# A change to a kernel

A Trainium2 kernel in raw Bass. Each change is traced through the code before it is run; then its result is given, and at the end why.

## The inputs

From the reference program:

~~~python
kernel_name = 'mk_cond_resid_d1_seqx_r2_44c137'
~~~

The reference program's inputs, by name, type and shape:

~~~text
x: float32 [8, 512, 512]
cond_64: float32 [8, 64]
L0_cond_wt: float32 [8, 512]
L0_cond_wg: float32 [8, 64]
L0_cond_w_gate: float32 [8, 512, 256]
L0_cond_w_up: float32 [8, 512, 256]
L0_cond_w_down: float32 [8, 256, 512]
L0_cond_sw_gate: float32 [512, 512]
L0_cond_sw_up: float32 [512, 512]
L0_cond_sw_down: float32 [512, 512]
~~~

## The kernel

This version passes the check below. Parts that the changes do not touch are left out, as marked.

~~~python
import concourse.bass as bass
from concourse import mybir
from contextlib import ExitStack
P = 128
T, H, NE, M, SM, G = 4096, 512, 8, 256, 512, 64
KH = H // P
KM = M // P
KS = SM // P
TOPK = 2
GT = 512
NG = T // GT
TPG = GT // P
NC = T // P
EARLY = 3
U = 4
TILES = T * TOPK // P + NE - 1
TURNS = -(-TILES // U)
LAST = TILES - (TURNS - 1) * U
SLOPE = 0.01
SG, SU, SD, FIRST_E = 0, 1, 2, 3
CHUNKS = FIRST_E + 2 * NE
GU_PART = KH * 2 * M
DN_PART = KM * H
E_SIZE = 2 * (GU_PART + DN_PART)
def gu(e):
    return FIRST_E + 2 * e
def dn(e):
    return FIRST_E + 2 * e + 1
FIRST_SUM = dn(5) + 1
MEASURE_A = [[gu(0)], [], [gu(2)], [gu(3)], [], [gu(7)], [], [], [], [], [], []]
MEASURE_B = [[dn(0)], [gu(1), dn(1)], [dn(2)], [], [dn(6)], [dn(7)], [], [], [], [], [], []]
MEASURE_DOWN = [[dn(3), gu(4), dn(4), gu(5), dn(5)], [], []]
HIGH_A = [[], [SD], [], [], [], [], [dn(0)], [dn(1)], [gu(4)], [], [dn(5)], [dn(6)]]
HIGH_B = [[], [], [], [], [], [gu(0)], [gu(1)], [gu(2)], [dn(4)], [gu(5)], [gu(6)], []]
HIGH_DOWN = [[], [dn(2), gu(3), dn(3)], [gu(7), dn(7)]]
LOW_A = [[], [SD], [], [], [], [], [], [], [], [], [], []]
LOW_B = [[], [], [], [], [], [], [gu(0), dn(0)], [gu(1)], [dn(3), gu(4)], [dn(4), gu(5)], [dn(5), gu(6)], [dn(6)]]
LOW_DOWN = [[], [dn(1), gu(2), dn(2), gu(3)], [gu(7), dn(7)]]
BEHIND_MEASURED = {gu(0): gu(5), dn(0): dn(5), gu(1): gu(7), dn(1): dn(7)}
BEHIND_SPLIT = {dn(2): dn(0), gu(3): gu(1), dn(3): dn(1), gu(4): gu(2), dn(4): dn(2), dn(5): dn(3), gu(6): gu(4),
                dn(6): dn(4), gu(7): gu(5), dn(7): dn(5)}
def split_count(n):
    return n + 1
C_ID, C_TRI, C_IOTA, C_REV, C_SCAN, C_TOK, C_W = 0, 128, 256, 384, 392, 648, 680
def moe_kernel(nc, x, xT, wtT, wgT, condT, w_gate, w_up, w_down, sw_gate, sw_up, sw_down, consts, out):
    F32, F32R, F16, BF16, I32 = (mybir.dt.float32, mybir.dt.float32r, mybir.dt.float16, mybir.dt.bfloat16,
                                 mybir.dt.int32)
    ALU, ACT, AX = mybir.AluOpType, mybir.ActivationFunctionType, mybir.AxisListType
    xT_v = xT.rearrange("(k p) t -> p k t", p=P)
    wtT_v = wtT.rearrange("(k p) e -> p k e", p=P)
    ctx = ExitStack()
    with ctx:
        def sb(name, shape, dt=F32):
            return ctx.enter_context(nc.sbuf_tensor(name, shape, dt))
        def under(name, shape, dt):
            with nc.sbuf_tensor(name, shape, dt) as t:
                return t
        def sem(name):
            return ctx.enter_context(nc.semaphore(name))
        def sems(name, n):
            return [sem(f"{name}{i}") for i in range(n)]
        WIDE = EARLY
        AHEAD = U - 1
        assert U == KH
        YW = 2 * TPG
        YB = 4
        slot_rows = nc.dram_tensor("slot_rows", (TILES * P, H), F32, kind="Internal").ap()
        ht_late = under("ht_late", [P, 2, KS, GT], F32R)
        wexp = sb("wexp", [P, NE * E_SIZE // 2])
        wexp16 = wexp[:, :].bitcast(F16)
        swgu = sb("swgu", [P, 2, 2, KH, SM], F16)
        swd = sb("swd", [P, 2, KS, H], F32R)
        def gu_part(e, part):
            at = e * E_SIZE + part * GU_PART
            return wexp16[:, at:at + GU_PART]
        def dn_part(e, part):
            at = e * E_SIZE + 2 * GU_PART + part * DN_PART
            return wexp16[:, at:at + DN_PART]
        cst = sb("cst", [P, C_W])
        tri = sb("tri", [P, P], BF16)
        ones = sb("ones", [P, P], BF16)
        wt_sb = sb("wt_sb", [P, KH, NE])
# ... lines 83 to 93 left out
        tok_h = sb("tok_h", [P, NC], F16)
        squares = sb("squares", [P, CHUNKS + 1])
        sq_all = sb("sq_all", [P, CHUNKS + 1])
        half_exp = sb("half_exp", [P, CHUNKS + 1], I32)
        scale = sb("scale", [P, CHUNKS + 1])
        inv = sb("inv", [P, CHUNKS + 1])
        x_squares = sb("x_squares", [P, NG])
        inv_sh = sb("inv_sh", [P, 2])
# ... lines 102 to 108 left out
        X = CHUNKS
        acc = sb("acc", [P, EARLY * TPG, H])
# ... lines 111 to 124 left out
        x_piece = htx[:, 2560:3072]
# ... lines 126 to 134 left out
        def flat(v):
            return v.rearrange("p c h -> p (c h)")
        def stage(n):
            if n < 2:
                return flat(acc[:, n * TPG:(n + 1) * TPG, :])
            spare = hot_t[:, 4096 + 2 * hw:4096 + 2 * hw + GU_PART]
            left, right = area2[:, 0:DN_PART], area2[:, DN_PART:2 * DN_PART]
            if n >= FIRST_E and n == dn((n - FIRST_E) // 2):
                return right if (n - FIRST_E) // 2 % 2 else left
            return {SD: area1[:, :], gu(0): flat(acc[:, TPG:2 * TPG, :]), gu(1): area1[:, :], gu(2): spare, gu(3): area1[:, :],
                    gu(4): spare, gu(5): flat(xa), gu(6): spare, gu(7): flat(xa)}[n]
        def measured(n):
            e = (n - FIRST_E) // 2
            if n == gu(5):
                return flat(acc[:, TPG:2 * TPG, :])
            if n == gu(7):
                return area1[:, :]
            if n == dn(5):
                return area2[:, 0:DN_PART]
            if n == dn(7):
                return area2[:, DN_PART:2 * DN_PART]
            at = (e % 3) * (E_SIZE // 2)
            return hot_t[:, at + GU_PART:at + GU_PART + DN_PART] if n == dn(e) else hot_t[:, at:at + GU_PART]
        def x_router(g):
            at = 5 * E_SIZE // 2 + (g - 4) * KH * GT
            return (flat(xa), xb[:, :], htx[:, 0:2048], htx[:, 2048:4096])[g] if g < 4 else wexp[:, at:at + KH * GT]
        def early(g):
            return isinstance(g, int) and g < EARLY
        scr = wexp[:, 4 * E_SIZE // 2:5 * E_SIZE // 2]
        hot_t = wexp[:, 5 * E_SIZE // 2:]
# ... lines 165 to 167 left out
                 for k in range(TOPK)]
        iota_t = hot_t[:, 4096 + 2 * hw:4096 + 2 * hw + GU_PART].bitcast(F16).rearrange("p (r c) -> p r c", c=NC)
        dump = [scr[:, k * 1024:(k + 1) * 1024].bitcast(BF16) for k in range(2)]
        def s3(i):
            return scr[:, i * 256:(i + 1) * 256].rearrange("p (c e) -> p c e", e=NE)
        logit, prob, keep, eq = s3(0), s3(1), s3(2), s3(3)
        hot1, hot2, rank, tmp = s3(4), s3(5), s3(6), s3(7)
        cnt_ec = scr[:, 2048:2304].rearrange("p (e c) -> p e c", e=NE)
        cum_ec = scr[:, 2304:2560].rearrange("p (e c) -> p e c", e=NE)
        small = scr[:, 2560:2880].rearrange("p (n c) -> p n c", n=10)
        etmp = scr[:, 2880:2920].rearrange("p (n e) -> p n e", n=5)
        eint = scr[:, 2920:2928].bitcast(I32)
        row_i = scr[:, 2944:3072].bitcast(I32).rearrange("p (n c) -> p n c", n=2 * TOPK)
        member = sb("member", [P, NC, NE], BF16)
        tile_cmp = sb("tile_cmp", [P, TILES, NE])
        bank = [ctx.enter_context(nc.psum_tensor(f"bank{i}", [P, 512], F32)) for i in range(8)]
        ps_g, ps_u, ps_p = bank[0:2], bank[2:4], bank[4:8]
        ps_gu, ps_y = bank[0:4], bank[4:8]
        ps_lt, ps_bias, ps_log, ps_rank, ps_cnt, ps_map = bank[6:8], bank[4], bank[5], bank[7], bank[6], bank[4]
        wt_in, cst_in = sem("wt_in"), sem("cst_in")
        xt_in = sems("xt_in", NG)
        xa_in = sem("xa_in")
        x1_in = sems("x1_in", KH)
        ch_in, ms_in = sems("ch_in", CHUNKS), sems("ms_in", CHUNKS)
        x_added = sem("x_added")
        cast = sem("cast")
        bias_mm, bias_ok = sem("bias_mm"), sem("bias_ok")
        lt_mm, lt_ok, log_tr = sem("lt_mm"), sem("lt_ok"), sem("log_tr")
        r_step = sem("r_step")
        exp_in, exp_ok = sem("exp_in"), sem("exp_ok")
        member_ok, rank_mm, tokens_ok, route_ok = sem("member_ok"), sem("rank_mm"), sem("tokens_ok"), sem("route_ok")
        iota_ok, hots_ok = sem("iota_ok"), sem("hots_ok")
        counts_ok, rows_ok, map_mm, map_ok = sem("counts_ok"), sem("rows_ok"), sem("map_mm"), sem("map_ok")
        xsq_act, xsq_dve, xsum_ok, xall_ok, xscale_ok = sem("xsq_act"), sem("xsq_dve"), sem("xsum_ok"), sem("xall_ok"), sem("xscale_ok")
        sq_ok, all_ok, scale_ok, hi_ok, lo_ok = sem("sq_ok"), sem("all_ok"), sem("scale_ok"), sem("hi_ok"), sem("lo_ok")
        xhi_ok, xlo_ok = sem("xhi_ok"), sem("xlo_ok")
        gu_mm, gs_ok, lg_ok, h_ok, hhi_ok, hlo_ok = (sem("gu_mm"), sem("gs_ok"), sem("lg_ok"), sem("h_ok"),
                                                     sem("hhi_ok"), sem("hlo_ok"))
        p_mm, p_ok = sem("p_mm"), sem("p_ok")
        eidx_ok, xg_in, xp_in = sem("eidx_ok"), sems("xg_in", 2), sem("xp_in")
        x_go, h_go = sem("x_go"), sem("h_go")
        xts_in, hts_in = sems("xts_in", U), sems("hts_in", U)
        exhi_ok, exlo_ok, eg_mm, eg_ok, elg_ok, eh_ok = (sem("exhi_ok"), sem("exlo_ok"), sem("eg_mm"),
# ... lines 211 to 221 left out
        def chunk_loads(n, st):
            if n < FIRST_E:
                v = st.rearrange("p (k n) -> p k n", k=KH)
                return [(v, (sw_gate, sw_up, sw_down)[n].rearrange("(k p) n -> p k n", p=P))]
            e = (n - FIRST_E) // 2
            if (n - FIRST_E) % 2:
                return [(st[:, 0:DN_PART].rearrange("p (k n) -> p k n", k=KM), w_down[e].rearrange("(k p) n -> p k n", p=P))]
            v = st.rearrange("p (k n) -> p k n", k=KH)
            return [(v[:, :, 0:M], w_gate[e].rearrange("(k p) n -> p k n", p=P)),
                    (v[:, :, M:2 * M], w_up[e].rearrange("(k p) n -> p k n", p=P))]
        def chunk_arrived(n):
            return 16 if n < FIRST_E or n == dn((n - FIRST_E) // 2) else 32
        def chunk_parts(n):
            st = stage(n)
            if n in (SG, SU):
                return st, swgu[:, n, 0].rearrange("p k n -> p (k n)"), swgu[:, n, 1].rearrange("p k n -> p (k n)")
            if n == SD:
                return st, swd[:, 0].rearrange("p k n -> p (k n)"), swd[:, 1].rearrange("p k n -> p (k n)")
            e = (n - FIRST_E) // 2
            if (n - FIRST_E) % 2:
                return st[:, 0:DN_PART], dn_part(e, 0), dn_part(e, 1)
            return st, gu_part(e, 0), gu_part(e, 1)
        @block.sync
        def _(sp):
            def load_chunk(n):
# ... lines 247 to 253 left out
                if n == gu(5):
                    sp.wait_ge(xhi_ok, EARLY * KH)
                    sp.wait_ge(xlo_ok, EARLY * KH)
                for dst, src in chunk_loads(n, stage(n)):
                    sp.dma_start(dst, src).then_inc(ch_in[n], 16)
# ... lines 259 to 273 left out
            def load_x(g):
                sp.wait_ge(xhi_ok, g * KH)
                sp.wait_ge(xlo_ok, g * KH)
                sp.dma_start(xa, xT_v[:, :, g * GT:(g + 1) * GT]).then_inc(xa_in, 16)
            sp.dma_start(wt_sb[:, :, :], wtT_v).then_inc(wt_in, 16)
            for j, g in enumerate(order):
                if j == 0:
                    for k in range(KH):
                        sp.dma_start(x_router(g)[:, k * GT:(k + 1) * GT], xT_v[:, k, g * GT:(g + 1) * GT]).then_inc(x1_in[k], 16)
                else:
                    sp.dma_start(x_router(g).rearrange("p (k t) -> p k t", k=KH), xT_v[:, :, g * GT:(g + 1) * GT]
                                 ).then_inc(xt_in[g], 16)
# ... lines 286 to 294 left out
            for e in range(NE):
                load_to_measure(gu(e))
                load_to_measure(dn(e))
                if e == 2:
                    load_x(1)
            for n in (gu(0), dn(0), gu(1), dn(1)):
                load_chunk(n)
            load_x(2)
            for n in range(gu(2), CHUNKS):
                load_chunk(n)
            def store_y(i, b):
                sp.wait_ge(ey_ok, i + 1)
                sp.dma_start(slot_rows[bass.ds(i * P, P), :], ysb[:, b, :]).then_inc(y_out[b], 16)
            def turn_x(i, b, first):
                sp.wait_ge(exlo_ok, i + 1)
                if first and b >= 2:
                    sp.wait_ge(p_mm, EARLY * TPG)
                sp.sem_inc(x_go, 1)
                sp.dma_start_transpose(xts[b], xrow[:, b % 2, :, :].rearrange("p s h -> p (s h)")).then_inc(xts_in[b], 16)
            def turn_h(i, b):
                sp.wait_ge(ehlo_ok, i + 1)
                sp.sem_inc(h_go, 1)
                sp.dma_start_transpose(hts[:, b, :, :], hrow[:, b % 2, :, :].rearrange("p s m -> p (s m)")).then_inc(hts_in[b], 16)
            def load_piece(k):
                if k:
                    sp.wait_ge(xlo_ok, EARLY * KH + k)
                sp.dma_start(x_piece, xT_v[:, k, EARLY * GT:(EARLY + 1) * GT]).then_inc(xp_in, 16)
            def turn(j, last=False):
                static = isinstance(j, int)
                for b in range(LAST if last else U):
                    i = j * U + b
                    if not (static and i < AHEAD):
                        store_y(i - AHEAD, (b - AHEAD) % U)
                    if not last:
                        turn_x(i + AHEAD, (b + AHEAD) % U, static and i + AHEAD < U)
                    turn_h(i, b)
                    if static and U <= i < U + 2 * KH and i % 2 == 0:
                        load_piece((i - U) // 2)
            turn_x(0, 0, True)
            turn_x(1, 1, True)
            turn_x(2, 2, True)
            for j in range(TURNS - 1):
                turn(j)
            turn(TURNS - 1, last=True)
            for i in range(TILES - AHEAD, TILES):
                store_y(i, i % U)
            def late(g, first=False, last=False, first_old=None, q0=None):
                for t in range(TPG):
                    if not first:
                        sp.wait_ge(z_out[t], g * 16 - 16 * EARLY)
                    if first and t == 0:
                        sp.wait_ge(exlo_ok, TILES)
                    if first and t == TPG // 2:
                        sp.wait_ge(ey_mm, TILES)
                    sp.dma_start(z[:, t, :], x[bass.ds((g * TPG + t) * P, P), :]).then_inc(z_in[t], 16)
                if not last:
                    sp.wait_ge(xhi_ok, g * KH + KH)
                    sp.wait_ge(xlo_ok, g * KH + KH)
                    sp.dma_start(xa_late, xT_v[:, :, bass.ds(g * GT + GT, GT)]).then_inc(xa_in, 16)
                if first_old is not None:
                    for o in range(TPG):
                        sp.wait_ge(comb_ok, q0 + 2 * (o + 1))
                        sp.dma_start(out[bass.ds((first_old + o) * P, P), :], acc[:, bass.ds(first_old + o, 1), :]
                                     .rearrange("p o h -> p (o h)")).then_inc(old_out, 16)
                for t in range(TPG):
                    sp.wait_ge(p_ok, g * TPG + (t + 1))
                    sp.dma_start(out[bass.ds((g * TPG + t) * P, P), :], z[:, t, :]).then_inc(z_out[t], 16)
            late(EARLY, first=True, first_old=0, q0=0)
            with sp.Fori(EARLY + 1, EARLY + WIDE) as g:
                late(g, first_old=g * TPG - TPG * EARLY, q0=g * YW - YW * EARLY)
            late(NG - 2)
            late(NG - 1, last=True)
            for t in range(TPG):
                sp.wait_ge(z_out[t], 16 * (NG - EARLY))
            sp.wait_ge(old_out, 16 * EARLY * TPG)
        @block.gpsimd
        def _(pool):
            def all_sum(n):
                pool.wait_ge(sq_ok, n + 1)
                nc.gpsimd.partition_all_reduce(sq_all[:, n:n + 1], squares[:, n:n + 1], P, bass.bass_isa.ReduceOp.add).then_inc(all_ok, 1)
            for n in (SG, SU):
                all_sum(n)
            pool.wait_ge(xsum_ok, 1)
            nc.gpsimd.partition_all_reduce(sq_all[:, X:X + 1], squares[:, X:X + 1], P, bass.bass_isa.ReduceOp.add).then_inc(xall_ok, 1)
            def sums(a, b):
                pool.wait_ge(sq_ok, b - 1)
                nc.gpsimd.partition_all_reduce(sq_all[:, a:b], squares[:, a:b], P, bass.bass_isa.ReduceOp.add).then_inc(all_ok, 1)
            def add_x(t):
                pool.wait_ge(p_ok, t + 1)
                nc.gpsimd.dma_start(acc[:, t, :], x[t * P:(t + 1) * P, :], accum_op=ALU.add).then_inc(x_added, 16)
            def index_x(i, b):
                nc.gpsimd.tensor_copy(idx_e[:, b:b + 1], slot_tok[:, bass.ds(i, 1)]).then_inc(eidx_ok, 1)
            def gather_x(b):
                nc.gpsimd.indirect_dma_start(out=xg[:, b % 2, :], out_offset=None, in_=x,
                                             in_offset=bass.IndirectOffsetOnAxis(ap=idx_e[:, b:b + 1], axis=0)
                                             ).then_inc(xg_in[b % 2], 16)
            def turn_x(i, b):
                pool.wait_ge(exlo_ok, i - 1)
                pool.wait_ge(eidx_ok, i + 1)
                index_x(i + 1, (b + 1) % U)
                gather_x(b)
            sums(FIRST_E, FIRST_SUM)
            sums(FIRST_SUM, CHUNKS)
            for t in range(2 * TPG):
                add_x(t)
            pool.wait_ge(map_ok, 1)
            index_x(0, 0)
            pool.wait_ge(hi_ok, split_count(gu(3)))
            pool.wait_ge(lo_ok, split_count(gu(3)))
            for b in range(2):
                pool.wait_ge(eidx_ok, b + 1)
                index_x(b + 1, b + 1)
                gather_x(b)
            for b in range(2, U):
                turn_x(b, b)
                add_x(2 * TPG + 2 * b - 4)
                add_x(2 * TPG + 2 * b - 3)
            with pool.Fori(1, TURNS - 1) as j:
                for b in range(U):
                    turn_x(j * U + b, b)
            for b in range(LAST - 1):
                turn_x(TILES - LAST + b, b)
            pool.wait_ge(exlo_ok, TILES - 2)
            pool.wait_ge(eidx_ok, TILES)
            gather_x(LAST - 1)
            def index_y(c, b):
                nc.gpsimd.tensor_copy(idx_c[:, b, :], pos[:, :, bass.ds(c, 1)].rearrange("p k o -> p (k o)")).then_inc(cidx_ok, 1)
            def gather_y(n, b):
                for k in range(TOPK):
                    nc.gpsimd.indirect_dma_start(out=yg[:, b, k, :], out_offset=None, in_=slot_rows,
                                                 in_offset=bass.IndirectOffsetOnAxis(ap=idx_c[:, n:n + 1, k:k + 1]
                                                                                     .rearrange("p n k -> p (n k)"), axis=0)
                                                 ).then_inc(yg_in[b], 16)
            def turn_y(q, n, c_next):
                if not isinstance(q, int) or q >= YB:
                    pool.wait_ge(comb_ok, q - (YB - 1))
                pool.wait_ge(cidx_ok, q + 1)
                index_y(c_next, (n + 1) % YW)
                gather_y(n, n % YB)
            def wide_order(g, old):
                return [c for t in range(TPG) for c in (g * TPG + t, old + t)] + [g * TPG + TPG]
            index_y(EARLY * TPG, 0)
            for b in range(U):
                pool.wait_ge(y_out[b], 16 * (TURNS - (b >= LAST)))
            tiles = wide_order(EARLY, 0)
            for n in range(YW):
                turn_y(n, n, tiles[n + 1])
            with pool.Fori(EARLY + 1, EARLY + WIDE) as g:
                tiles = wide_order(g, g * TPG - TPG * EARLY)
                for n in range(YW):
                    turn_y(g * YW + (n - YW * EARLY), n, tiles[n + 1])
            q0 = YW * WIDE
            for q in range(q0, NC - 1):
                turn_y(q, q % YW, (EARLY + WIDE) * TPG + q - q0 + 1)
            pool.wait_ge(comb_ok, NC - YB)
            pool.wait_ge(cidx_ok, NC)
            gather_y((NC - 1) % YW, (NC - 1) % YB)
        @block.scalar
        def _(act):
            A, C = nc.scalar.activation, ACT.Copy
            def square(n):
                act.wait_ge(ch_in[n], chunk_arrived(n))
                v, high, _ = chunk_parts(n)
                A(high.bitcast(BF16), v, ACT.Square, accum_out=squares[:, n:n + 1]).then_inc(sq_ok, 1)
            def measure(n):
                act.wait_ge(ms_in[n], chunk_arrived(n))
                A(measured(n), measured(n), ACT.Square, accum_out=squares[:, n:n + 1]).then_inc(sq_ok, 1)
            def high(n):
# ... lines 463 to 466 left out
                else:
# ... lines 468 to 473 left out
                    if n == gu(7):
                        act.wait_ge(lo_ok, split_count(gu(6)))
                    act.wait_ge(scale_ok, n + 1 if n < FIRST_E else 3 if n < FIRST_SUM else 4)
                    A(hi, v, C, scale=scale[:, n:n + 1]).then_inc(hi_ok, 1)
            def rows_out(g):
                if g == 1:
                    act.wait_ge(lo_ok, split_count(gu(0)))
                if g == 2:
                    act.wait_ge(lo_ok, split_count(gu(7)))
                for t in range(TPG):
                    act.wait_ge(p_mm, g * TPG + t + 1)
                    A(acc[:, g * TPG + t, :], ps_p[t][:, :], C).then_inc(p_ok, 1)
            for j in range(1, NG, 2):
                act.wait_ge(xt_in[order[j]], 16)
# ... lines 488 to 500 left out
            def x_high(g):
                src, dst = (xa, xhl_early) if early(g) else (xa_late, xhl_late)
                if isinstance(g, int) and g == 0:
                    act.wait_ge(xscale_ok, 1)
                    act.wait_ge(lt_mm, order.index(1) + 1)
                else:
                    act.wait_ge(xa_in, g * 16 if early(g) else g * 16 - 16)
                    act.wait_ge(gu_mm, g * KS)
                for k in range(KH):
                    A(dst[:, 0, k, :], src[:, k, :], C, scale=scale[:, X:X + 1]).then_inc(xhi_ok, 1)
            def shared_gate(s, b, first=False):
                act.wait_ge(gu_mm, s + 1)
                if not first:
                    act.wait_ge(hlo_ok, s - 1)
                A(gs[:, b, :], ps_g[b][:, :], C, scale=inv_sh[:, 0:1]).then_inc(gs_ok, 1)
            def h_high(s, m, ht):
                act.wait_ge(h_ok, s + 1)
                A(ht[:, 0, m, :], gs[:, m % 2, :], C).then_inc(hhi_ok, 1)
            def x_high_e(i, b, arrived, turned=None):
                act.wait_ge(xg_in[b % 2], arrived)
                if turned is not None:
                    act.wait_ge(xts_in[(b - 2) % U], turned)
                A(xrow[:, b % 2, 0, :], xg[:, b % 2, :], C, scale=scale[:, X:X + 1]).then_inc(exhi_ok, 1)
# ... lines 524 to 526 left out
            for g in range(EARLY):
                for m in range(KS):
# ... lines 529 to 541 left out
                    if s == 2:
                        act.wait_ge(sq_ok, dn(2))
                        A(iota_t, cst[:, C_IOTA:C_IOTA + P].unsqueeze(2).to_broadcast([P, P, NC]), C)
                        A(tok_h[:, :], cst[:, C_TOK:C_TOK + NC], C).then_inc(iota_ok, 1)
# ... lines 546 to 556 left out
            def gate_out(i, b, first=False):
                act.wait_ge(eg_mm, i + 1)
                if not first:
                    act.wait_ge(hsq_ok, i - 1)
                A(ge[:, b % 2, :], ps_gu[b][:, 0:M], C, scale=inv_gu[:, bass.ds(i, 1)]).then_inc(eg_ok, 1)
            def h_square(i, b):
                act.wait_ge(eh_ok, i + 1)
                A(ge[:, b % 2, :], he[:, b % 2, :], ACT.Square, accum_out=h_sq[:, b:b + 1]).then_inc(hsq_ok, 1)
            def h_high_e(i, b, turned=None):
                act.wait_ge(hscale_ok, i + 1)
                if turned is not None:
                    act.wait_ge(hts_in[(b - 2) % U], turned)
                A(hrow[:, b % 2, 0, :], he[:, b % 2, :], C, scale=h_scale[:, b:b + 1]).then_inc(ehhi_ok, 1)
            def y_rows(i, b, stored=None):
                act.wait_ge(ey_mm, i + 1)
                if stored is not None:
                    act.wait_ge(y_out[b], stored)
                A(ysb[:, b, :], ps_y[b][:, :], C, scale=y_scale[:, b:b + 1]).then_inc(ey_ok, 1)
            def turn(j, last=False):
                static = isinstance(j, int)
                for b in range(LAST if last else U):
                    i = j * U + b
                    gate_out(i, b, first=static and i < 2)
                    if not last:
                        x_high_e(i + AHEAD, (b + AHEAD) % U, j * 32 + 16 * ((b + AHEAD) // 2 + 1),
                                 j * 16 + 16 * ((b + AHEAD - 2) // U + 1))
                    h_square(i, b)
                    if b >= AHEAD:
                        y_rows(i - AHEAD, b - AHEAD, None if static and j == 0 else j * 16)
                    elif not (static and j == 0):
                        y_rows(i - AHEAD, b - AHEAD + U, None if static and j == 1 else j * 16 - 16)
                    if b >= 2:
                        h_high_e(i, b, j * 16 + 16)
                    else:
                        h_high_e(i, b, None if static and j == 0 else j * 16)
                    if static and U <= i < U + 2 * KH and i % 2:
                        k = (i - U) // 2
                        act.wait_ge(xp_in, 16 * (k + 1))
                        A(xhl_late[:, 0, k, :], x_piece, C, scale=scale[:, X:X + 1]).then_inc(xhi_ok, 1)
            act.wait_ge(tiles_ok, 1)
            x_high_e(2, 2, 32, 16)
# ... lines 598 to 617 left out
        def _(dve):
            step = [0]
            def then(ins):
                step[0] += 1
                ins.then_inc(r_step, 1)
                dve.wait_ge(r_step, step[0])
            def bc(v):
                return v.unsqueeze(2).to_broadcast([P, NC, NE])
            V = nc.vector
            TWO23 = float(1 << 23)
            def power(sq, ex, sc, iv):
                then(V.tensor_scalar(ex, sq.bitcast(I32), 24, None, ALU.logical_shift_right))
                V.tensor_scalar(sc.bitcast(I32), ex, -TWO23, 204 * TWO23, ALU.mult, ALU.add)
                return V.tensor_scalar(iv.bitcast(I32), ex, TWO23, 50 * TWO23, ALU.mult, ALU.add)
            def chunk_scale(n):
                dve.wait_ge(all_ok, n + 1)
                c = slice(n, n + 1)
                power(sq_all[:, c], half_exp[:, c], scale[:, c], inv[:, c]).then_inc(scale_ok, 1)
            def chunk_low(n):
                v, hi, lo = chunk_parts(n)
                dve.wait_ge(hi_ok, split_count(n))
                if n == SD:
                    V.tensor_tensor(lo, v, hi, ALU.subtract).then_inc(lo_ok, 1)
                else:
                    V.scalar_tensor_tensor(lo, v, scale[:, n:n + 1], hi, ALU.mult, ALU.subtract).then_inc(lo_ok, 1)
            def chunk_scales(a, b, sums):
                dve.wait_ge(all_ok, sums)
                c = slice(a, b)
                power(sq_all[:, c], half_exp[:, c], scale[:, c], inv[:, c]).then_inc(scale_ok, 1)
            def x_scale():
                dve.wait_ge(xsq_act, NG // 2)
                dve.wait_ge(xsq_dve, NG // 2)
                V.tensor_reduce(squares[:, X:X + 1], x_squares[:, :], AX.X, ALU.add).then_inc(xsum_ok, 1)
                dve.wait_ge(xall_ok, 1)
                then(power(sq_all[:, X:X + 1], half_exp[:, X:X + 1], scale[:, X:X + 1], inv[:, X:X + 1]))
                V.tensor_scalar(inv_sh[:, 0:2], inv[:, SG:SU + 1], inv[:, X:X + 1], None, ALU.mult).then_inc(xscale_ok, 1)
            for j, g in enumerate(order):
# ... lines 655 to 663 left out
                if j == 0:
                    dve.wait_ge(bias_mm, 1)
                    V.tensor_copy(bias_sb[:, :], ps_bias[0:NE, 0:NG]).then_inc(bias_ok, 1)
                    dve.wait_ge(bias_ok, 1)
                if j == NG - 1:
# ... lines 669 to 672 left out
                V.tensor_scalar(lt[:, j % 2, :], ps_lt[j % 2][0:NE, :], bias_sb[:, g:g + 1], 0.5,
                                ALU.add, ALU.mult).then_inc(lt_ok, 1)
                if j == 1:
                    chunk_scale(SG)
# ... lines 677 to 681 left out
            def x_low(g):
                src, dst = (xa, xhl_early) if early(g) else (xa_late, xhl_late)
                for k in range(KH):
                    dve.wait_ge(xhi_ok, g * KH + (k + 1))
                    V.scalar_tensor_tensor(dst[:, 1, k, :], src[:, k, :], scale[:, X:X + 1], dst[:, 0, k, :],
                                           ALU.mult, ALU.subtract).then_inc(xlo_ok, 1)
            mx, den, m1, m2, r1, r2, wsum = (small[:, i] for i in range(7))
            x_low(0)
# ... lines 690 to 703 left out
            def second_choice():
                then(V.scalar_tensor_tensor(keep, hot1, -2.0, prob, ALU.mult, ALU.add))
                then(V.tensor_reduce(m2, keep, AX.X, ALU.max))
                then(V.tensor_tensor(eq, keep, bc(m2), ALU.is_equal))
                then(V.tensor_tensor(eq, eq, rev, ALU.mult))
                then(V.tensor_reduce(r2, eq, AX.X, ALU.max))
                then(V.tensor_tensor(hot2, rev, bc(r2), ALU.is_equal))
                V.tensor_tensor(member[:, :, :], hot1, hot2, ALU.add).then_inc(member_ok, 1)
            end = etmp[:, 2]
            def weights():
                then(V.tensor_tensor(wsum, m1, m2, ALU.add))
                then(V.tensor_scalar(wsum, wsum, 1e-20, None, ALU.add))
                then(V.reciprocal(wsum, wsum))
                V.tensor_tensor(wts[:, 0, :], m1, wsum, ALU.mult)
                V.tensor_tensor(wts[:, 1, :], m2, wsum, ALU.mult)
            def counts():
                dve.wait_ge(rank_mm, 1)
                V.tensor_copy(rank, ps_rank[:, 0:NC * NE].rearrange("p (c e) -> p c e", e=NE))
                V.tensor_copy(cnt_ec, ps_cnt[:, 0:NC * NE].rearrange("p (c e) -> p e c", e=NE)).then_inc(counts_ok, 1)
                dve.wait_ge(counts_ok, 1)
            def positions():
                cnt_f = cnt_ec.rearrange("p e c -> p (e c)")
                cum_f = cum_ec.rearrange("p e c -> p (e c)")
                then(V.tensor_tensor_scan(cum_f, cst[:, C_SCAN:C_SCAN + NE * NC], cnt_f, 0.0, ALU.mult, ALU.add))
                then(V.tensor_tensor(cnt_ec, cum_ec, cnt_ec, ALU.subtract))
                then(V.tensor_tensor(rank, rank, cnt_ec.rearrange("p e c -> p c e"), ALU.add))
            def tiles_of_experts():
                tot, tiles, _, base, one = (etmp[:, i] for i in range(5))
                then(V.tensor_scalar(tot, cum_ec[:, :, NC - 1], float(P - 1), None, ALU.add))
                then(V.tensor_copy(eint, tot))
                then(V.tensor_scalar(eint, eint, 7, None, ALU.logical_shift_right))
                then(V.tensor_copy(tiles, eint))
                then(V.memset(one, 1.0))
                then(V.tensor_tensor_scan(end, one, tiles, 0.0, ALU.mult, ALU.add))
                then(V.tensor_tensor(base, end, tiles, ALU.subtract))
                then(V.tensor_scalar(base, base, float(P), None, ALU.mult))
                then(V.tensor_tensor(rank, rank, base.unsqueeze(1).to_broadcast([P, NC, NE]), ALU.add))
# ... lines 741 to 754 left out
            def tile_hots():
                tb = [P, TILES, NE]
                then(V.tensor_tensor(tile_cmp[:, :, :], cst[:, C_IOTA:C_IOTA + NE].unsqueeze(1).to_broadcast(tb),
                                     tile_f[:, :].unsqueeze(2).to_broadcast(tb), ALU.is_equal))
            def tile_scales(down):
                tb = [P, TILES, NE]
                prod = gs_t[:, 0:TILES * NE].rearrange("p (t e) -> p t e", e=NE)
                dve.wait_ge(hlo_ok, EARLY * KS)
                src, dst = inv[:, FIRST_E + down:CHUNKS:2], (inv_gu, inv_dn)[down]
                dve.wait_ge(scale_ok, 4)
                then(V.tensor_tensor(prod, tile_cmp[:, :, :], src.unsqueeze(1).to_broadcast(tb), ALU.mult))
                then(V.tensor_reduce(dst[:, :], prod, AX.X, ALU.add))
                if not down:
                    V.tensor_scalar(inv_gu[:, :], inv_gu[:, :], inv[:, X:X + 1], None, ALU.mult).then_inc(tiles_ok, 1)
            def hot_tiles(k):
                tb = [P, TILES, NC]
                dve.wait_ge(sq_ok, dn(4))
                dve.wait_ge(iota_ok, 1)
                V.tensor_tensor(hot_v[k], iota_t[:, 0:TILES, :], row_h[:, TOPK + k, :].unsqueeze(1).to_broadcast(tb), ALU.is_equal
                                ).then_inc(hots_ok, 1)
                dve.wait_ge(hots_ok, k + 1)
                V.tensor_tensor(hot_v[k], hot_v[k], tok_h[:, :].unsqueeze(1).to_broadcast(tb), ALU.mult).then_inc(tokens_ok, 1)
            def hot_rows(k):
                dve.wait_ge(sq_ok, dn(6))
                V.tensor_tensor(hot_row[:, k], iota_t, row_h[:, k, :].unsqueeze(1).to_broadcast([P, P, NC]), ALU.is_equal
                                ).then_inc(rows_ok, 1)
            def shared_h(s, m, ht, chunks=()):
                b = m % 2
                g = gs[:, b, :]
                dve.wait_ge(gs_ok, s + 1)
                V.scalar_tensor_tensor(g, g, SLOPE, g, ALU.mult, ALU.max).then_inc(lg_ok, 1)
                dve.wait_ge(lg_ok, s + 1)
                V.scalar_tensor_tensor(g, ps_u[b][:, :], inv_sh[:, 1:2], g, ALU.mult, ALU.mult).then_inc(h_ok, 1)
                for n in chunks:
                    chunk_low(n)
                dve.wait_ge(hhi_ok, s + 1)
                V.tensor_tensor(ht[:, 1, m, :], g, ht[:, 0, m, :], ALU.subtract).then_inc(hlo_ok, 1)
            def add_p(rows, g, t):
                dve.wait_ge(p_mm, g * TPG + (t + 1))
                V.tensor_tensor(rows, ps_p[t][:, :], rows, ALU.add).then_inc(p_ok, 1)
            def x_low_e(i, b):
                dve.wait_ge(exhi_ok, i + 1)
                V.scalar_tensor_tensor(xrow[:, b % 2, 1, :], xg[:, b % 2, :], scale[:, X:X + 1], xrow[:, b % 2, 0, :],
                                       ALU.mult, ALU.subtract).then_inc(exlo_ok, 1)
            def token_slots():
                dve.wait_ge(map_mm, 1)
                V.tensor_scalar(slot_tok[:, :], ps_map[:, 0:TILES], float(T // 2), None, ALU.add).then_inc(map_ok, 1)
            for g in range(EARLY):
                for m in range(KS):
                    s = g * KS + m
                    if s == 2:
                        counts()
                    shared_h(s, m, ht_early, LOW_A[s])
                    if s == 0:
                        second_choice()
                    if s == 1:
                        weights()
                    if s == KS:
                        hot_tiles(0)
                    if s == KS + 1:
                        hot_tiles(1)
                        hot_rows(0)
                        hot_rows(1)
                    if m == KS - 1 and g + 1 < EARLY:
                        x_low(g + 1)
                    if s == 2 * KS + 1:
                        token_slots()
                        chunk_scales(FIRST_SUM, CHUNKS, 4)
                    for n in LOW_B[s]:
                        chunk_low(n)
                if g == 0:
                    positions()
                    tiles_of_experts()
                    slots()
                    chunk_scales(FIRST_E, FIRST_SUM, 3)
                if g == EARLY - 1:
                    for i in range(2):
                        x_low_e(i, i)
                for n in LOW_DOWN[g]:
                    chunk_low(n)
            tile_hots()
            tile_scales(1)
            tile_scales(0)
            dve.wait_ge(tiles_ok, 1)
            def expert_h(i, b, first, last=False):
                g, h = ge[:, b % 2, :], he[:, b % 2, :]
                dve.wait_ge(eg_ok, i + 1)
                V.scalar_tensor_tensor(g, g, SLOPE, g, ALU.mult, ALU.max).then_inc(elg_ok, 1)
                dve.wait_ge(elg_ok, i + 1)
                if not first:
                    dve.wait_ge(ehlo_ok, i - 1)
                V.scalar_tensor_tensor(h, ps_gu[b][:, M:2 * M], inv_gu[:, bass.ds(i, 1)], g, ALU.mult, ALU.mult
                                       ).then_inc(eh_ok, 1)
                if not last:
                    x_low_e(i + AHEAD, (b + AHEAD) % U)
                c = slice(b, b + 1)
                dve.wait_ge(hsq_ok, i + 1)
                V.tensor_scalar(h_exp[:, c], h_sq[:, c].bitcast(I32), 24, None, ALU.logical_shift_right).then_inc(hexp_ok, 1)
                dve.wait_ge(hexp_ok, i + 1)
                V.tensor_scalar(h_scale[:, c].bitcast(I32), h_exp[:, c], -TWO23, 204 * TWO23, ALU.mult, ALU.add
                                ).then_inc(hscale_ok, 1)
                V.tensor_scalar(h_inv[:, c].bitcast(I32), h_exp[:, c], TWO23, 50 * TWO23, ALU.mult, ALU.add
                                ).then_inc(hinv_ok, 1)
                dve.wait_ge(hinv_ok, i + 1)
# ... lines 859 to 863 left out
            x_low_e(2, 2)
            for i in range(U * (TURNS - 1)):
                b = i % U
                if i >= U:
                    dve.wait_ge(ey_ok, i - AHEAD)
                expert_h(i, b, i < 2)
                if U <= i < U + 2 * KH and i % 2:
                    k = (i - U) // 2
                    dve.wait_ge(xhi_ok, EARLY * KH + k + 1)
                    V.scalar_tensor_tensor(xhl_late[:, 1, k, :], x_piece, scale[:, X:X + 1], xhl_late[:, 0, k, :],
                                           ALU.mult, ALU.subtract).then_inc(xlo_ok, 1)
            for b in range(LAST):
                i = TILES - LAST + b
                dve.wait_ge(ey_ok, i - AHEAD)
                expert_h(i, b, False, last=True)
            def combine(rows, c, q, b, turns):
                dve.wait_ge(yg_in[b], turns * 32)
                V.scalar_tensor_tensor(rows, yg[:, b, 0, :], wts[:, 0, bass.ds(c, 1)], rows, ALU.mult, ALU.add
                                       ).then_inc(half_ok, 1)
                dve.wait_ge(half_ok, q + 1)
                return V.scalar_tensor_tensor(rows, yg[:, b, 1, :], wts[:, 1, bass.ds(c, 1)], rows, ALU.mult, ALU.add
                                              ).then_inc(comb_ok, 1)
            def late(g, q0, first_old=None):
                per = 2 if first_old is not None else 1
                n = 0
                for m in range(KS):
                    shared_h(g * KS + m, m, ht_late)
                    if m == KS - 1 and not (isinstance(g, int) and g == NG - 1):
                        x_low(g + 1)
                    for _ in range((0, per, per, 2 * per)[m]):
                        t = n // per
                        q = q0 + n
                        turns = q // YB + 1 if isinstance(q, int) else g * (YW // YB) + (n // YB + 1 - EARLY * YW // YB)
                        if n % per == 0:
                            dve.wait_ge(z_in[t], g * 16 - 16 * (EARLY - 1))
                            combine(z[:, t, :], g * TPG + t, q, n % YB, turns)
                        else:
                            row = acc[:, bass.ds(first_old + t, 1), :].rearrange("p o h -> p (o h)")
                            combine(row, first_old + t, q, n % YB, turns)
                        n += 1
                for t in range(TPG):
                    dve.wait_ge(comb_ok, q0 + n)
                    add_p(z[:, t, :], g, t)
            dve.wait_ge(x_added, 16 * EARLY * TPG)
            late(EARLY, 0, first_old=0)
            with dve.Fori(EARLY + 1, EARLY + WIDE) as g:
                late(g, g * YW - YW * EARLY, first_old=g * TPG - TPG * EARLY)
            late(NG - 2, YW * WIDE)
            late(NG - 1, YW * WIDE + TPG)
        @block.tensor
        def _(pe):
            mm = nc.tensor.matmul
            ident = cst[:, C_ID:C_ID + P]
            PASSES = ((0, 0), (0, 1), (1, 0))
            pe.wait_ge(wt_in, 16)
            def logits_tr(j):
                pe.wait_ge(lt_ok, j + 1)
                for t in range(TPG):
                    c = order[j] * TPG + t
                    last = nc.tensor.transpose(ps_log[:, c * NE:(c + 1) * NE], lt[:, j % 2, t * P:(t + 1) * P],
                                               ident[0:NE, 0:NE])
                last.then_inc(log_tr, 1)
            for j, g in enumerate(order):
# ... lines 927 to 930 left out
                for k in range(KH):
                    if j == 0:
                        pe.wait_ge(x1_in[k], 16)
                    last = mm(ps_lt[j % 2][0:NE, :], wt_sb[:, k, :], x_router(g)[:, k * GT:(k + 1) * GT],
                              start=k == 0, stop=k == KH - 1)
                last.then_inc(lt_mm, 1)
                if j == 0:
                    pe.wait_ge(cst_in, 48)
                    mm(ps_bias[0:NE, 0:NG], wg_sb[:, :], cond_sb[:, :], start=True, stop=True).then_inc(bias_mm, 1)
                if j >= 1:
                    logits_tr(j - 1)
            logits_tr(NG - 1)
            def gate_up(s, m, g, first=False):
                b = m % 2
                xhl = xhl_early if early(g) else xhl_late
                if not first:
                    pe.wait_ge(h_ok, s - 1)
                for which, ps in ((0, ps_g), (1, ps_u)):
                    n = 0
                    for k in range(KH):
                        if m == 0 and which == 0:
                            pe.wait_ge(xlo_ok, g * KH + (k + 1))
                        for wp, xp in PASSES:
                            last = mm(ps[b][:, :], swgu[:, which, wp, k, m * P:(m + 1) * P], xhl[:, xp, k, :],
                                      start=n == 0, stop=n == 3 * KH - 1)
                            n += 1
                last.then_inc(gu_mm, 1)
            def down(g):
                ht = ht_early if early(g) else ht_late
                for m in range(KS):
                    if m == 0 and early(g) and g == 2:
                        pe.wait_ge(map_ok, 1)
                    pe.wait_ge(hlo_ok, g * KS + (m + 1))
                    for t in range(TPG):
                        if m == 0 and not (early(g) and g == 0):
                            pe.wait_ge(p_ok, g * TPG + (t + 1 - TPG))
                        if m == 0 and t == 2 and early(g) and g == 0:
                            pe.wait_ge(counts_ok, 1)
                        for n, (hp, wp) in enumerate(PASSES):
                            last = mm(ps_p[t][:, :], ht[:, hp, m, t * P:(t + 1) * P], swd[:, wp, m, :],
                                      start=m == 0 and n == 0, stop=m == KS - 1 and n == 2)
                        if m == KS - 1:
                            last.then_inc(p_mm, 1)
            def slot_map():
                pe.wait_ge(rows_ok, TOPK)
                pe.wait_ge(tokens_ok, TOPK)
                pe.wait_ge(p_ok, 2 * TPG)
                n = 0
                for k in range(TOPK):
                    for c in range(NC):
                        last = mm(ps_map[:, 0:TILES], hot_row[:, k, :, c], hot_v[k][:, :, c],
                                  start=n == 0, stop=n == TOPK * NC - 1)
                        n += 1
                last.then_inc(map_mm, 1)
            pe.wait_ge(lo_ok, 2)
            for g in range(EARLY):
                for m in range(KS):
                    s = g * KS + m
                    gate_up(s, m, g, first=s < 2)
                    if s == 2 * KS:
                        slot_map()
                    if s == 2:
                        pe.wait_ge(cast, 1)
                        pe.wait_ge(member_ok, 1)
                        mem = member[:, :, :].rearrange("p c e -> p (c e)")
                        mm(ps_rank[:, 0:NC * NE], tri[:, :], mem, start=True, stop=True)
                        mm(ps_cnt[:, 0:NC * NE], ones[:, :], mem, start=True, stop=True).then_inc(rank_mm, 1)
                if g == 0:
                    pe.wait_ge(lo_ok, SD + 1)
                down(g)
            def expert_gate_up(i, b, turned, first, e):
                pe.wait_ge(xts_in[b], turned)
                if not first:
                    pe.wait_ge(eh_ok, i - (U - 1))
                n = 0
                for wp in range(2):
                    for k in range(KH):
                        w = wexp16[:, bass.ds(e * E_SIZE + (wp * GU_PART + k * 2 * M), 2 * M)]
                        for xp in range(2 - wp):
                            last = mm(ps_gu[b][:, :], xts[b][:, xp * KH + k, :], w, start=n == 0, stop=n == 3 * KH - 1)
                            n += 1
                last.then_inc(eg_mm, 1)
# ... lines 1013 to 1025 left out
            def expert(i):
                return nc.tensor.value_load(tile_exp[0:1, bass.ds(i, 1)], min_val=0, max_val=NE - 1)
            pe.wait_ge(route_ok, 1)
            pe.wait_ge(lo_ok, CHUNKS)
            def turn(j, last=False):
                static = isinstance(j, int)
                for b in range(LAST if last else U):
                    i = j * U + b
                    expert_gate_up(i, b, j * 16 + 16, static and i < U, expert(i))
                    if static and i == AHEAD:
                        pe.wait_ge(p_ok, EARLY * TPG)
                    if b >= AHEAD:
                        expert_down(i - AHEAD, b - AHEAD, j * 16 + 16, static and i < U + AHEAD, expert(i - AHEAD))
                    elif not (static and i < AHEAD):
                        expert_down(i - AHEAD, b - AHEAD + U, j * 16, static and i < U + AHEAD, expert(i - AHEAD))
# ... lines 1041 to 1043 left out
            def last_down(i):
                expert_down(i, i % U, 16 * (i // U + 1), False, expert(i))
# ... lines 1046 to 1058 left out
def kernel(**inputs):
# ... lines 1060 to 1062 left out
    def lay(a):
        return np.ascontiguousarray(a)
# ... lines 1065 to 1083 left out
    args = [nc.dram_tensor(n, a.shape, mybir.dt.from_np(a.dtype), kind="ExternalInput").ap() for n, a in arrays.items()]
    args.append(nc.dram_tensor("out_dram", (T, H), mybir.dt.float32, kind="ExternalOutput").ap())
# ... lines 1086 to 1089 left out
~~~

## The check

Each version is built for the chip and then run in the instruction-level simulator with its race detector on. The run must end, and the outputs must be finite and agree with the reference within bounds. A version can fail by a data race, a semaphore race, a deadlock, NaN or inf, wrong values, a read of memory that it has not written, or a refusal by the build. The simulator fills memory that was never written with NaN and refuses most reads of bytes that still belong to an earlier tile.

## Change 1, to the kernel above

~~~diff
--- before.py
+++ after.py
@@ -61,6 +61,7 @@
             return [sem(f"{name}{i}") for i in range(n)]
         WIDE = EARLY
         AHEAD = U - 1
+        ROWS_AT = 14
         assert U == KH
         YW = 2 * TPG
         YB = 4
@@ -183,13 +184,13 @@
         bank = [ctx.enter_context(nc.psum_tensor(f"bank{i}", [P, 512], F32)) for i in range(8)]
         ps_g, ps_u, ps_p = bank[0:2], bank[2:4], bank[4:8]
         ps_gu, ps_y = bank[0:4], bank[4:8]
-        ps_lt, ps_bias, ps_log, ps_rank, ps_cnt, ps_map = bank[6:8], bank[4], bank[5], bank[7], bank[6], bank[4]
+        ps_lt, ps_bias, ps_log, ps_rank, ps_cnt, ps_map = bank[6:8], bank[4], bank[5], bank[7], bank[6], bank[1]
         wt_in, cst_in = sem("wt_in"), sem("cst_in")
         xt_in = sems("xt_in", NG)
         xa_in = sem("xa_in")
         x1_in = sems("x1_in", KH)
         ch_in, ms_in = sems("ch_in", CHUNKS), sems("ms_in", CHUNKS)
-        x_added = sem("x_added")
+        xr_in, x_added = sem("xr_in"), sem("x_added")
         cast = sem("cast")
         bias_mm, bias_ok = sem("bias_mm"), sem("bias_ok")
         lt_mm, lt_ok, log_tr = sem("lt_mm"), sem("lt_ok"), sem("log_tr")
@@ -319,6 +320,13 @@
                 if k:
                     sp.wait_ge(xlo_ok, EARLY * KH + k)
                 sp.dma_start(x_piece, xT_v[:, k, EARLY * GT:(EARLY + 1) * GT]).then_inc(xp_in, 16)
+            def load_row(t):
+                if t:
+                    sp.wait_ge(x_added, t)
+                else:
+                    sp.wait_ge(xlo_ok, EARLY * KH + KH)
+                    sp.wait_ge(p_ok, EARLY * TPG)
+                sp.dma_start(x_piece, x[t * P:(t + 1) * P, :]).then_inc(xr_in, 16)
             def turn(j, last=False):
                 static = isinstance(j, int)
                 for b in range(LAST if last else U):
@@ -330,6 +338,8 @@
                     turn_h(i, b)
                     if static and U <= i < U + 2 * KH and i % 2 == 0:
                         load_piece((i - U) // 2)
+                    if (i - ROWS_AT) in range(0, 4 * EARLY * TPG, 4):
+                        load_row((i - ROWS_AT) // 4)
             turn_x(0, 0, True)
             turn_x(1, 1, True)
             turn_x(2, 2, True)
@@ -380,8 +390,8 @@
                 pool.wait_ge(sq_ok, b - 1)
                 nc.gpsimd.partition_all_reduce(sq_all[:, a:b], squares[:, a:b], P, bass.bass_isa.ReduceOp.add).then_inc(all_ok, 1)
             def add_x(t):
-                pool.wait_ge(p_ok, t + 1)
-                nc.gpsimd.dma_start(acc[:, t, :], x[t * P:(t + 1) * P, :], accum_op=ALU.add).then_inc(x_added, 16)
+                pool.wait_ge(xr_in, 16 * (t + 1))
+                nc.gpsimd.tensor_tensor(acc[:, t, :], acc[:, t, :], x_piece, ALU.add).then_inc(x_added, 1)
             def index_x(i, b):
                 nc.gpsimd.tensor_copy(idx_e[:, b:b + 1], slot_tok[:, bass.ds(i, 1)]).then_inc(eidx_ok, 1)
             def gather_x(b):
@@ -395,8 +405,6 @@
                 gather_x(b)
             sums(FIRST_E, FIRST_SUM)
             sums(FIRST_SUM, CHUNKS)
-            for t in range(2 * TPG):
-                add_x(t)
             pool.wait_ge(map_ok, 1)
             index_x(0, 0)
             pool.wait_ge(hi_ok, split_count(gu(3)))
@@ -407,11 +415,10 @@
                 gather_x(b)
             for b in range(2, U):
                 turn_x(b, b)
-                add_x(2 * TPG + 2 * b - 4)
-                add_x(2 * TPG + 2 * b - 3)
-            with pool.Fori(1, TURNS - 1) as j:
-                for b in range(U):
-                    turn_x(j * U + b, b)
+            for i in range(U, TILES - LAST):
+                turn_x(i, i % U)
+                if (i - ROWS_AT - 7) in range(0, 4 * EARLY * TPG, 4):
+                    add_x((i - ROWS_AT - 7) // 4)
             for b in range(LAST - 1):
                 turn_x(TILES - LAST + b, b)
             pool.wait_ge(exlo_ok, TILES - 2)
@@ -817,9 +824,6 @@
                         hot_rows(1)
                     if m == KS - 1 and g + 1 < EARLY:
                         x_low(g + 1)
-                    if s == 2 * KS + 1:
-                        token_slots()
-                        chunk_scales(FIRST_SUM, CHUNKS, 4)
                     for n in LOW_B[s]:
                         chunk_low(n)
                 if g == 0:
@@ -832,6 +836,9 @@
                         x_low_e(i, i)
                 for n in LOW_DOWN[g]:
                     chunk_low(n)
+                    if n == dn(1):
+                        token_slots()
+                        chunk_scales(FIRST_SUM, CHUNKS, 4)
             tile_hots()
             tile_scales(1)
             tile_scales(0)
@@ -904,7 +911,7 @@
                 for t in range(TPG):
                     dve.wait_ge(comb_ok, q0 + n)
                     add_p(z[:, t, :], g, t)
-            dve.wait_ge(x_added, 16 * EARLY * TPG)
+            dve.wait_ge(x_added, EARLY * TPG)
             late(EARLY, 0, first_old=0)
             with dve.Fori(EARLY + 1, EARLY + WIDE) as g:
                 late(g, g * YW - YW * EARLY, first_old=g * TPG - TPG * EARLY)
@@ -958,8 +965,8 @@
             def down(g):
                 ht = ht_early if early(g) else ht_late
                 for m in range(KS):
-                    if m == 0 and early(g) and g == 2:
-                        pe.wait_ge(map_ok, 1)
+                    if m == KS - 1 and early(g) and g == 1:
+                        slot_map()
                     pe.wait_ge(hlo_ok, g * KS + (m + 1))
                     for t in range(TPG):
                         if m == 0 and not (early(g) and g == 0):
@@ -974,7 +981,7 @@
             def slot_map():
                 pe.wait_ge(rows_ok, TOPK)
                 pe.wait_ge(tokens_ok, TOPK)
-                pe.wait_ge(p_ok, 2 * TPG)
+                pe.wait_ge(h_ok, 2 * KS)
                 n = 0
                 for k in range(TOPK):
                     for c in range(NC):
@@ -986,9 +993,9 @@
             for g in range(EARLY):
                 for m in range(KS):
                     s = g * KS + m
+                    if s == 2 * KS + 1:
+                        pe.wait_ge(map_ok, 1)
                     gate_up(s, m, g, first=s < 2)
-                    if s == 2 * KS:
-                        slot_map()
                     if s == 2:
                         pe.wait_ge(cast, 1)
                         pe.wait_ge(member_ok, 1)
~~~

### Trace

1. Hunks in order.
 - `ROWS_AT = 14`: a constant.
 - `ps_map` moves from `bank[4]` (also `ps_p[0]`) to `bank[1]` (also `ps_g[1]`); `xr_in` is new.
 - SP: `load_row(t)` fills `x_piece` from `x`, called for i = 14, 18, ..., 58.
 - Pool: `add_x` becomes a `tensor_tensor` on `acc[:, t, :]` and `x_piece`, and `x_added` counts by 1.
 - Pool: the early `add_x` calls go, the `Fori` becomes a Python loop, and `add_x` runs at i = 21, 25, ..., 65.
 - DVE: `token_slots` and `chunk_scales(FIRST_SUM, CHUNKS, 4)` move from s = 9 to after `chunk_low(dn(1))`; the late wait becomes `EARLY * TPG`.
 - PE: `slot_map` moves into `down(1)` at m = 3; its `p_ok` wait becomes `h_ok`; the `map_ok` wait moves to before `gate_up` of s = 9.

2. Constants: TILES = 64 + 7 = 71, TURNS = 18, LAST = 3, TILES - LAST = 68. `range(0, 4 * EARLY * TPG, 4)` has 12 members. SP hits i = 14 + 4t for t = 0..11 (last 58, below 68). Pool hits i = 21 + 4t (last 65, inside `range(U, 68)`). Both make twelve calls. SP calls `turn` from a Python `for`, so i is an integer and the membership test is legal.

3. Operands of the new add. `acc[:, t, :]` is [128, 512] and F32 by default in `sb`. `x_piece = htx[:, 2560:3072]` is 512 wide, takes `xT_v` by an SP DMA, and the SP and ACT queues cannot cast, so it is as wide as the input. Both are SBUF; the Trainium skill bars GPSIMD from PSUM only and names `tensor_tensor` as an operation it runs. The row slice of `x` is [128, 512]. Writing in place is elementwise, within each core's own partitions.

4. Is `x_piece` free when `load_row(0)` writes it? The earlier users are `load_piece(0..3)` at SP i = 4, 6, 8, 10. ACT reads each piece, then DVE reads it and increments `xlo_ok`, reaching 12 + 4 = 16. `sp.wait_ge(xlo_ok, EARLY * KH + KH)` waits for 16, and each DVE read waits on `xhi_ok`, so ACT's read is behind it too. While those pieces were in use, the xts, hts, xrow and ysb buffers were already turning over, so the later tiles bring no new owner. That slot is free.

5. Does the add on Pool see a written `acc` row? It no longer waits on `p_ok` itself. SP waits `p_ok >= 12` before `load_row(0)`; for t > 0 SP is later on the same stream. The DMA increments `xr_in`, and Pool waits `16 * (t + 1)`. The chain from `rows_out` to SP to DMA to Pool is complete.

6. Can two row loads share the semaphore count? `load_row(t)` waits `x_added >= t`, which follows `add_x(t-1)`, itself behind `xr_in >= 16t`. One load is in flight at a time, so 16(t+1) has only one meaning; the same wait protects the overwrite of `x_piece`. Trip t = 5: SP i = 34 waits 5, Pool adds row 4 at i = 37 after `xr_in >= 80`.

7. Does SP at i = 14 + 4t, waiting for Pool at i = 17 + 4t, close a cycle? Just before, SP passed `turn_x(i + 3)`, with `exlo_ok >= 18 + 4t`. That count needs the gather of tile 17 + 4t, so Pool has already passed that gather; the next instruction there is `add_x(t-1)`, waiting on a load issued at SP i = 10 + 4t. Nothing further from SP is required. For t = 0, SP waits on ACT and DVE counts only: p_ok of 12 was already needed by PE at i = 3, and xlo_ok 16 comes from DVE at i = 11, before the `ehlo_ok >= 15` SP has just met. Last: SP i = 58 waits 11, Pool adds row 10 at i = 61 and row 11 at 65. No cycle.

8. Who reads `acc` afterwards? DVE waits `x_added >= 12`, the full count, before `late`. If `z` shares bytes with `x_piece` (placement not printed), SP's first `z` load waits `exlo_ok >= 71`. That needs gathers after `index_x(67)`, whose completion Pool awaits; each Q7 core takes instructions in order, so `add_x(11)` is behind it. ACT's late writes to `ht_late` wait on `h_ok`, past DVE's own wait. Closed.

9. Bank 1 under the moved map. Its previous writer is `gate_up` s = 7 (b = 1), read by ACT `shared_gate(7)`. `h_ok >= 8` follows `gs_ok >= 8`, so that read is finished when `slot_map` writes. DVE reads it after `map_mm`. PE's s = 8 uses banks 0 and 2; s = 9 is the next write to bank 1 and stands behind `pe.wait_ge(map_ok, 1)`. The Trainium skill says a start matmul clears bits over its whole bank; the open accumulations of `down(1)` are in banks 4 to 7, so they survive. 71 columns fit one bank.

10. Removed waits: `p_ok, 2 * TPG` and `map_ok` in `down(2)` guarded bank 4, which the map no longer touches. Their side effect was that map_ok implied p_ok of 8, and Pool also waited for it through the early adds. Does any gather lean on that? Pool still waits `hi_ok` and `lo_ok` for `gu(3)` before gathering. The placement of `xg` is not printed, yet those waits are the ones that guard its staging.

11. Does DVE deadlock at `token_slots`? It now waits `map_mm` after `chunk_low(dn(1))`. PE reaches `slot_map` after m = 0..2 of `down(1)`, needing hlo_ok up to 7, p_ok of 4, h_ok of 8, rows_ok 2 and tokens_ok 2. DVE has issued `shared_h(7)`, `hot_tiles` and `hot_rows` (s = 4, 5) before. p_ok of 4 comes from `rows_out(0)`; its call site is not printed. It precedes `rows_out(1)`, and staging loads ACT could meet by the end of g = 1 are at most behind `dn(1)` (`BEHIND_SPLIT[dn(3)]`), which DVE has already split. So ACT does not need DVE's `gu(2)` split to reach it.

12. `chunk_scales` waits `all_ok >= 4`, from Pool's second `sums`, at `sq_ok >= 18`. The last measurements are in `MEASURE_A[5]` and `MEASURE_B[5]`, so ACT finishes them by s = 5; Pool waits on no later event before that. `scale_ok` goes 1, 2, 3, 4 in the same order, and its users, `gu(6)` onward, come later.

13. Then PE at s = 8 needs xlo_ok of 12 (`x_low(2)`, before the split lists on DVE), and at s = 9 map_ok, which DVE gives with no need of s = 8. `slot_map` is a closure name bound before the call to `down`. Writes over the hot tables by `high` have waits not printed; the map reads them earlier than before, so those reads only move away from the writes.

14. Weighing: every traced count and bank closes. The riskiest new access is `slot_map` in bank 1, closed by `h_ok, 2 * KS` on one side and `map_ok` before s = 9 on the other; next is the reuse of `x_piece`, closed by `x_added, t`. The remaining doubt is the unprinted placement of `slot_tok` and `xg`. The forecast is that the version passes.

Verdict before the run: it passes the check (chance of passing: 87 in 100).

### Result

The version passed the check. It also gave the right result on a Trainium2 chip.

## Why change 1 passed

A near version deadlocked:

~~~text
DeadlockException: Deadlock detected!
simulate(): machine quiescent with 11 timeline(s) still parked — deadlock:
  Core 0: SP waits for ACT, ACT waits for PL, PL waits for SP.
  The program has branches, so an instruction said to be still to come may never run.
  Core 0: SP is stuck at I-294 (DMACopy, kernel.py:308): ey_ok (Sem222) is 12 and must be >= 13. ACT I-2170 (Activation, kernel.py:581) would add 1, but comes 4 instructions after I-2164, where ACT is stuck; 58 more instructions would add to it.
[cut]
~~~

From that version to this one:

~~~diff
--- before.py
+++ after.py
@@ -62,5 +62,5 @@
         WIDE = EARLY
         AHEAD = U - 1
-        ROWS_AT = 4 * U
+        ROWS_AT = 14
         assert U == KH
         YW = 2 * TPG
@@ -339,6 +339,6 @@
                     if static and U <= i < U + 2 * KH and i % 2 == 0:
                         load_piece((i - U) // 2)
-                    if ROWS_AT <= i < ROWS_AT + 2 * EARLY * TPG and i % 2 == 0:
-                        load_row((i - ROWS_AT) // 2)
+                    if (i - ROWS_AT) in range(0, 4 * EARLY * TPG, 4):
+                        load_row((i - ROWS_AT) // 4)
             turn_x(0, 0, True)
             turn_x(1, 1, True)
@@ -418,6 +418,6 @@
             for i in range(U, TILES - LAST):
                 turn_x(i, i % U)
-                if ROWS_AT <= i < ROWS_AT + 2 * EARLY * TPG and i % 2:
-                    add_x((i - ROWS_AT) // 2)
+                if (i - ROWS_AT - 7) in range(0, 4 * EARLY * TPG, 4):
+                    add_x((i - ROWS_AT - 7) // 4)
             for b in range(LAST - 1):
                 turn_x(TILES - LAST + b, b)
~~~

The likeliest place to break was the loop between SP and Pool. In the passing version Pool meets `add_x(t)` at i = 21 + 4t, after `turn_x(i, i % U)`, while SP issues `load_row(t)` at i = 14 + 4t. To get there SP needs `exlo_ok` at 18 + 4t, thus the gather of tile 17 + 4t, which Pool issues four tiles before it waits. `pool.wait_ge(xr_in, 16 * (t + 1))` can therefore always be met.

In the near version Pool ran `add_x(0)` at i = 17, and SP's `load_row(0)` stood at i = 16. SP hung at i = 15: `store_y(12)` waits for `ey_ok` of 13. On ACT, `y_rows(12)` comes after `x_high_e(18)`, which needs the gather of tile 18. Pool issues that gather after `add_x(0)`, which waits for SP. This is the printed circle SP, ACT, PL, SP; that ACT's wait is the one in `x_high_e(18)` is likely, since the message names only I-2164.

The rule comes from the code: each queue runs in order, so a load must not stand behind work that needs gathers the waiting Pool has not issued. The chip also gave the right result.

The trace in hindsight. The forecast was right. Step 7 decided it: SP's `exlo_ok >= 18 + 4t` and "Pool has already passed that gather". It recounts: `turn_x(i + 3)` is tile 17 + 4t, `add_x(t-1)` falls at i = 17 + 4t, and the last pair is 58 and 65. It left out SP's `ey_ok` wait, where the near version stuck; that wait leads to the same gather.

Step 11 rests on the unprinted call site of `rows_out(0)`, step 13 on unprinted waits in `high`, and step 10 on the unprinted place of `xg`. The pass settles these for the simulated schedule; the chip gave the right result too. Step 14 ranks `slot_map` above the row loads, though the near version broke at the loads.

To carry over. When a wait is added to a queue that feeds a pipeline, compute which iteration the awaited instruction's own queue must have reached, through all the engines between, and check that the waiting queue has already issued that iteration's work.
